# A change to a kernel

A Trainium2 kernel in raw Bass. Each change is traced through the code before it is run; then its result is given, and at the end why.

## The inputs

From the reference program:

~~~python
kernel_name = 'mk_xattn_ffn_d1_seqx_r2_d04bd8'
~~~

The reference program's inputs, by name, type and shape:

~~~text
x: float32 [4, 2048, 512]
ctx_768: float32 [4, 77, 384]
L0_xattn_Wq: float32 [512, 512]
L0_xattn_bq: float32 [512]
L0_xattn_Wk: float32 [384, 512]
L0_xattn_bk: float32 [512]
L0_xattn_Wv: float32 [384, 512]
L0_xattn_bv: float32 [512]
L0_xattn_Wo: float32 [512, 512]
L0_xattn_bo: float32 [512]
L0_ffn_expert_embeddings: float32 [8, 512]
L0_ffn_first_linear: float32 [8, 1024, 512]
L0_ffn_second_linear: float32 [8, 512, 1024]
~~~

## The kernel

This version passes the check below. Parts that the changes do not touch are left out, as marked.

~~~python
from contextlib import ExitStack
import numpy as np
import concourse.bass as bass
from concourse import mybir
F32 = mybir.dt.float32
F16 = mybir.dt.float16
I32 = mybir.dt.int32
U32 = mybir.dt.uint32
ALU = mybir.AluOpType
ACT = mybir.ActivationFunctionType
AX_X = mybir.AxisListType.X
RMAX = bass.bass_isa.ReduceOp.max
P = 128
SLAB = 212832
B, SEQ, D = 4, 2048, 512
N = B * SEQ
T = N // P
TG = 2
NG = T // TG
GW = TG * P
TPB = SEQ // P
CK, NKV, HEADS = 384, 77, 16
GK = 4 * NKV
KALL = HEADS * NKV
NCH = (KALL + P - 1) // P
E, I, CAP = 8, 1024, 1024
EPS = 1e-5
CLAMP = 10000.0
DH = 32
PSC = 1024.0
XT = 9
# ... lines 32 to 38 stand in the diff
RANK = {
# ... lines 40 to 66 stand in the diff
READY = {"l_ctx": 6.0, "l_wk": 6.5, "l_bk": 6.5, "l_bq": 6.5, "l_wq": 12.0, "l_s": 14.0, "l_x": 18.0, "l_wv": 15.0,
         "l_bv": 16.0, "l_bo": 20.0, "l_wo": 24.0, "l_em": 26.0, "c_w": 7.0, "c_kb": 6.5, "c_i": 12.0}
STEP = 0.3
LATENCY = 0.230685
LANDING = 1.6
MOVE = {"l_x": 1.0, "l_s": 1.0, "st_o": 1.0, "st_x": 1.0, "pT": 3.6, "l_w": 7.0, "st_s": 0.4}
SPREAD = {"choose": 2.5, "choose2": 2.5, "rank2": 2.5}
# ... lines 74 to 87 stand in the diff
    def __init__(self):
        self.queues = {n: [] for n in ("pe", "act", "dve", "pool", "sp")}
        self.count = {}
        self.at = {}
        self.seen = {}
        self.tape = None
    def _waits(self, eng, after):
        for key in after:
            if key is None:
                continue
            name, value = self.at[key]
# ... lines 99 to 101 left out
    def do(self, eng, fn, after=(), mark=None):
        if self.tape is not None:
            self.tape[-1].append(("do", eng, fn, mark, 0, list(after)))
            return
        self._waits(eng, after)
        if mark is None:
            self.queues[eng].append(("do", fn, None, 0))
            return
        name = SHARED.get(mark[0], mark[0])
        self.count[name] = self.count.get(name, 0) + 1
        self.at[mark] = (name, self.count[name])
        self.queues[eng].append(("do", fn, name, 1))
    def dma(self, eng, fn, mark, slot=0, after=()):
# ... lines 115 to 120 left out
        self.at[mark] = (name, self.count[name])
# ... lines 122 to 130 left out
def xattn_moe(nc, x, ctxT, wq, bq, wk, bk, wv, bv, wo, bo, embT, w1T, w2T, out, xrow):
    ctx = ExitStack()
    with ctx:
        slab = ctx.enter_context(nc.sbuf_tensor("slab", [P, SLAB], mybir.dt.uint8))
        base = nc.sbuf_base - SLAB
        place = [base]
        def size_of(shape, dt):
            return (int(np.prod(shape[1:])) * (2 if dt == F16 else 4) + 31) // 32 * 32
        def sb(name, shape, dt):
            t = nc.alloc_sbuf_tensor_at(name, shape, dt, offset=place[0])
            place[0] += size_of(shape, dt)
            assert place[0] <= base + SLAB, (name, place[0] - base)
            return t
        identf = sb("identf", [P, P], F32)
        onesh = sb("onesh", [P, P], F16)
# ... lines 146 to 152 stand in the diff
        warm = sb("warm", [P, 2], F32)
        bos = sb("bos", [P, D], F32)
        bqs = sb("bqs", [P, 4], F32)
        bks = sb("bks", [P, 4], F32)
        bqt = sb("bqt", [P, 4], F32)
        scr = sb("scr", [P, 64], F32)
        lim = sb("lim", [P, 8], F32)
        idx = sb("idx", [P, 64], I32)
        acc = sb("acc", [P, 64], F32)
        top = sb("top", [P, 64], F32)
        gix = sb("gix", [P, 64], I32)
# ... lines 164 to 170 left out
        vb = sb("vb", [P, B, 2, len(PAIRS), P], F16)
# ... lines 172 to 184 left out
        sd = sb("sd", [P, SDB, KALL], F32)
# ... lines 186 to 192 left out
        x1 = sb("x1", [P, XO, D], F32)
        x1T = sb("x1T", [P, 2, 4, P], F32)
        oT_end = place[0]
        st6 = sb("st6", [P, 4, 6], F32)
        st6b = sb("st6b", [P, 4, 6], F32)
# ... lines 198 to 207 stand in the diff
        m8 = sb("m8", [P, RMAXN, E], F32)
        ix = sb("ix", [P, RMAXN, E], U32)
        ef = sb("ef", [P, RMAXN, 2], F32)
        dd = sb("dd", [P, RMAXN], F32)
        ex = sb("ex", [P, RMAXN], F32)
        den = sb("den", [P, RMAXN], F32)
        gw = sb("gw", [P, RMAXN, 2], F32)
        vd = sb("vd", [P, RMAXN, 2], F32)
        oh = sb("oh", [P, RMAXN, 2, E], F32)
        mask = sb("mask", [P, RMAXN, E], F16)
        pm = sb("pm", [P, RMAXN, 2, E], F32)
        pk = sb("pk", [P, RMAXN, 2], F32)
        pi = sb("pi", [P, RMAXN, 2], I32)
        hc = sb("hc", [P, 2, RMAXN, 2], I32)
        hcf = sb("hcf", [P, RMAXN, 2], F32)
        stt = sb("stt", [P, 2, RMAXN, XR - D], F32)
        rowf = sb("rowf", [P, 2, RMAXN, 2], F32)
        colf = sb("colf", [P, 2, RMAXN, 2], F32)
        pick = sb("pick", [P, 2, TG, 2, P], F16)
# ... lines 227 to 229 left out
        put = sb("put", [P, 2, TG, 2, 64], F16)
# ... lines 231 to 261 left out
        ps = ctx.enter_context(nc.psum_tensor("ps", [P, 8, 512], F32))
        banks = [ps[:, i, :] for i in range(8)]
        bT, bM = banks[0], banks[7]
        bS, bA = banks[1:5], banks[5:7]
        pl = Plan()
        do, dma = pl.do, pl.dma
        free = {"T": None, "M": None, "S0": ("kf", 3), "S1": ("vf", 3), "A0": None, "A1": None}
# ... lines 269 to 277 left out
        def load_x(t):
# ... lines 279 to 289 left out
        for t in range(2, 4):
            load_x(t)
        dma("sp", lambda e: e.dma_start(bos[:, :], bo.partition_broadcast(P)), ("l_bo",))
        dma("sp", lambda e: e.dma_start(wof[:, :, :], wo.rearrange("(c p) n -> p c n", p=P)), ("l_wo",))
        for t in range(4, XT):
            load_x(t)
        dma("sp", lambda e: e.dma_start(embs[:, :, :], embT.rearrange("(c p) n -> p c n", p=P)), ("l_em",))
# ... lines 297 to 300 left out
        do("pool", lambda e: e.memset(onesh[:, :], 1.0), mark=("c_z", 1))
        do("pool", lambda e: e.affine_select(out=identf[:, :], in_=identf[:, :], compare_op=ALU.not_equal, fill=1.0,
                                             base=0, pattern=[[-1, P]], channel_multiplier=1),
           after=[("c_z", 1)], mark=("c_i", 0))
        do("pool", lambda e: e.memset(onesf[:, :], 1.0), mark=("c_i", 1))
# ... lines 306 to 323 stand in the diff
        def scale_of(n, name, k):
            r, m = scr[:, 10 + n:11 + n], scr[:, 20 + n:21 + n]
            do("dve", lambda e: e.tensor_scalar(m.bitcast(I32), r.bitcast(I32), 0x7F800000, None, ALU.bitwise_and),
               after=[(name, "r")], mark=(name + "m", 0))
            yield
# ... lines 329 to 331 left out
            do("dve", lambda e: e.tensor_scalar(scr[:, 50 + n:51 + n], m, 2.0 ** -k, None, ALU.mult),
# ... lines 333 to 395 left out
        def values_copy(b):
            do("act", lambda e: e.copy(vf[0:NKV, b, :], bS[2 + b % 2][0:NKV, :]), after=[("vmm", b)], mark=("vf", b))
        def values_max():
            do("dve", lambda e: e.tensor_reduce(scr[0:NKV, 2:3], flat3(vf[0:NKV, :, :]), AX_X, ALU.max,
                                                apply_absolute_value=True), after=[("vf", 3), ("s_z", 0)],
               mark=("a_v",))
            yield
            reduce_max(2, "scv", ("a_v",))
        pieces = [(n, c, h, max(NKV * h, P * c), min(NKV * (h + 1), P * (c + 1))) for n, (g, c) in enumerate(PAIRS)
                  for h in range(4 * g, 4 * g + 4)]
        pieces = [piece for piece in pieces if piece[3] < piece[4]]
        places = [(b, *piece) for b in range(B) for piece in pieces]
        vdm = {b: ("l_vb", len(pieces) * (b + 1) - 1) for b in range(B)}
        def values_split():
            yield from scale_of(2, "scv", 4)
            yield from split("v16", flat3(vsh[0:NKV, 0]), flat3(vsh[0:NKV, 1]), flat3(vf[0:NKV, :, :]), sv[0:NKV],
                             [k_sv, ("wq16", "lo")])
        def values_place(k):
            b, n, c, h, lo, hi = places[k]
# ... lines 415 to 421 stand in the diff
            reduce_max(3, "sco", ("a_o",))
        def output_split():
            yield from scale_of(3, "sco", 5)
            yield from split("wo16", flat3(woh[:, 0]), flat3(woh[:, 1]), flat3(wof[:, :, :]), so, [k_so])
        def factors():
            do("dve", lambda e: e.tensor_scalar(lim[:, 0:1], isq, isk, DH ** -0.5, ALU.mult, ALU.mult),
               after=[k_sk, k_sq], mark=("lim", 0))
            yield
            do("dve", lambda e: e.reciprocal(lim[:, 3:4], lim[:, 0:1]), after=[("lim", 0)], mark=("lim", 1))
            yield
            do("dve", lambda e: e.tensor_scalar(lim[:, 1:2], lim[:, 3:4], CLAMP, None, ALU.mult),
               after=[("lim", 1)], mark=("lim", 2))
            do("dve", lambda e: e.tensor_scalar(lim[:, 2:3], lim[:, 3:4], -CLAMP, None, ALU.mult),
               after=[("lim", 1)], mark=("lim", 3))
            do("dve", lambda e: e.tensor_scalar(lim[:, 4:5], lim[:, 0:1], -1.0, None, ALU.mult),
               after=[("lim", 0)], mark=("lim", 5))
        def out_factor():
            do("dve", lambda e: e.tensor_scalar(scr[:, 34:35], isv, iso, 1.0 / PSC, ALU.mult, ALU.mult),
               after=[k_sv, k_so], mark=("lim", 4))
        co = scr[:, 34:35]
        def back(name, t, n, *more):
            return (name, t - n, *more) if t >= n else None
# ... lines 444 to 446 left out
        def ln1_stats(t):
            moments("ln", xs[:, t % 2, :], st6, t, mv1[:, t, :], [("l_s", t)])
        def rsqrt_ops(v, y, h, var, y_out):
            newton = [lambda e: e.tensor_tensor(h, y, y, ALU.mult),
                      lambda e: e.scalar_tensor_tensor(h, h, -0.5, v, ALU.mult, ALU.mult)]
            step = lambda o: [lambda e: e.scalar_tensor_tensor(o, h, 1.5, y, ALU.add, ALU.mult)]
            return [lambda e: e.tensor_scalar(v, var, EPS, None, ALU.add),
# ... lines 454 to 459 stand in the diff
            t0, t1 = x_batch[b]
# ... lines 461 to 476 stand in the diff
               mark=("xb", t))
        def tx(t):
            for k in range(4):
                do("pe", lambda e, k=k: e.transpose(bT[:, k * P:(k + 1) * P], xnf[:, t % 2, k * P:(k + 1) * P],
                                                    identf[:, :]),
                   after=[("n1", t), free["T"], ("c_i", 0)], mark=("tx", t) if k == 3 else None)
            free["T"] = ("xTl", t)
        def tx_hi(t):
            G, j = divmod(t, TG)
            do("act", lambda e: e.copy(xnT[:, G % 2, 0:4, j * P:(j + 1) * P],
                                       bT[:, :].rearrange("p (k n) -> p k n", k=4)),
               after=[("tx", t), back("q", G, 2, 3)], mark=("xTh", t))
        def tx_lo(t):
            G, j = divmod(t, TG)
# ... lines 491 to 500 left out
        def q_mm(G, g):
            n, was = take("A", ("q", G, g))
# ... lines 503 to 511 left out
        def halves(key, hi, src, after, bias=None):
            n = ring[0] % 4
            copy = part[:, n, :]
            was = ring[1 + n]
# ... lines 516 to 521 left out
        def low(key, hi, lo):
            copy = bank_of["half", key]
            do("pool", lambda e: e.tensor_tensor(lo, copy, hi, ALU.subtract), after=[(key[0] + "f", *key[1:])],
               mark=(key[0] + "lo", *key[1:]))
        def q_hi(G, g):
            n = bank_of["q", G, g]
            halves(("q", G, g), qT[:, G % 2, 0, g, :], bA[n][:, 0:GW],
                   [("q", G, g), back("s", TG * G + TG - 1, 2 * TG, 3), ("bqt",)], bqt[:, g:g + 1])
        def q_lo(G, g):
            low(("q", G, g), qT[:, G % 2, 0, g, :], qT[:, G % 2, 1, g, :])
        def s_mm(t, g):
            G, j = divmod(t, TG)
            b, half = t // TPB, g // 2
            for i, (a, c) in enumerate(((0, 0), (0, 1), (1, 0))):
                do("pe", lambda e, a=a, c=c, i=i: e.matmul(
                    bS[g][:, 0:GK], qT[:, G % 2, a, g, j * P:(j + 1) * P],
                    kbv(b, c)[:, g].rearrange("p j k -> p (j k)"), start=(i == 0), stop=(i == 2)),
# ... lines 539 to 579 stand in the diff
        def p_norm(t):
            if t < 2:
                do("pool", lambda e: e.memset(ph[:, t, :, KALL:NCH * P], 0.0),
                   after=[("kb0", 3), ("kb1", 3), ("v16", "lo")], mark=("pz", t))
            do("pool", lambda e: e.tensor_tensor(
                heads(t), heads(t), rr[:, t % 2, :].unsqueeze(2).to_broadcast([P, HEADS, NKV]), ALU.mult),
               after=[("r", t)], mark=("pn", t))
        def p_hi(t):
            do("act", lambda e: e.activation(ph[:, t % 2, 0, 0:KALL], sd[:, t % SDB, :], ACT.Copy, scale=PSC),
               after=[("pn", t), ("pz", 1 if t else 0), back("pT", t, 2)], mark=("phi", t))
        def p_lo(t):
            do("dve", lambda e: e.scalar_tensor_tensor(ph[:, t % 2, 1, 0:KALL], sd[:, t % SDB, :], PSC,
                                                       ph[:, t % 2, 0, 0:KALL], ALU.mult, ALU.subtract),
               after=[("phi", t)], mark=("plo", t))
        def p_T(t):
            G, j = divmod(t, TG)
# ... lines 596 to 599 left out
        def pv_mm(G, g):
            b = G * TG // TPB
            n, was = take("A", ("pv", G, g))
            free[f"A{n}"] = ("of", G, g)
            todo = [(k, c, a, d) for k, (gg, c) in enumerate(PAIRS) if gg == g for a, d in ((0, 0), (0, 1), (1, 0))]
# ... lines 605 to 611 left out
        def o_hi(G, g):
# ... lines 613 to 617 left out
        def o_mm(t):
            G, j = divmod(t, TG)
            n, was = take("A", ("o", t))
# ... lines 621 to 635 left out
        def store_o(t):
            dma("sp", lambda e: e.dma_start(o_t[t], x1[:, t % XO, :]), ("st_o", t), t % XO, after=[("x1", t)])
        def store_x(t):
            dma("sp", lambda e: e.dma_start(xr_t[t][:, 0:D], x1[:, t % XO, :]), ("st_x", t), t % XO,
                after=[("x1", t)])
        def t2(t):
            s = t % XO
            for k in range(4):
                do("pe", lambda e, k=k: e.transpose(bT[:, k * P:(k + 1) * P], x1[:, s, k * P:(k + 1) * P],
                                                    identf[:, :]),
                   after=[("x1", t), free["T"]], mark=("t2", t) if k == 3 else None)
            free["T"] = ("x1T", t)
        def t2_copy(t):
            do("act", lambda e: e.copy(x1T[:, t % 2, :, :].rearrange("p k n -> p (k n)"), bT[:, :]),
               after=[("t2", t), back("lg", t, 2)], mark=("x1T", t))
        def emb_center():
            for k in range(4):
                do("pe", lambda e, k=k: e.matmul(bM[:, 0:E], onesf[:, :], embs[:, k, :], start=(k == 0),
                                                 stop=(k == 3)),
                   after=[("l_em",), ("c_i", 1)], mark=("esum",) if k == 3 else None)
            yield
            do("dve", lambda e: e.tensor_scalar(embm[:, :], bM[:, 0:E], -1.0 / D, None, ALU.mult),
               after=[("esum",)], mark=("embc", 0))
            free["M"] = ("embc", 0)
            yield
            do("dve", lambda e: e.tensor_tensor(embc[:, :, :], embs[:, :, :],
                                                embm[:, :].unsqueeze(1).to_broadcast([P, 4, E]), ALU.add),
               after=[("embc", 0)], mark=("embc", 1))
        r_span = [(sum(RG[:g]), sum(RG[:g + 1])) for g in range(len(RG))]
        span_of = [g for g, n in enumerate(RG) for _ in range(n)]
        def logits(t):
            G = span_of[t]
            j = t - r_span[G][0]
            for k in range(4):
                do("pe", lambda e, k=k: e.matmul(bM[:, E * j:E * (j + 1)], x1T[:, t % 2, k, :], embc[:, k, :],
                                                 start=(k == 0), stop=(k == 3)),
                   after=[("x1T", t), free["M"], ("embc", 1), ("lgc", G - 1) if G else None],
                   mark=("lg", t) if k == 3 else None)
        def choose(G):
            t0, t1 = r_span[G]
            n = t1 - t0
            two = lambda a: a[:, 0:n, :].rearrange("p j k -> p (j k)")
            do("dve", lambda e: e.tensor_copy(lg[:, 0:n, :], bM[:, 0:n * E].rearrange("p (j e) -> p j e", j=n)),
               after=[("lg", t1 - 1), ("sx", G - 1) if G else None], mark=("lgc", G))
            free["M"] = ("lgc", G)
# ... lines 681 to 686 left out
                do("dve", lambda e, j=j: e.max_index(ix[:, j, :], m8[:, j, :], lg[:, j, :]), after=[("m8", G, j)],
                   mark=("ix", G, j))
                if j % 4 == 3:
                    yield
            do("dve", lambda e: e.tensor_tensor(dd[:, 0:n], m8[:, 0:n, 1], m8[:, 0:n, 0], ALU.subtract),
# ... lines 692 to 702 stand in the diff
                                                       stt[:, G % 2, 0:n, 0], ALU.mult, ALU.mult),
               after=after, mark=("n2w", G, "m"))
            yield
            do("act", lambda e: e.activation(ex[:, 0:n], dd[:, 0:n], ACT.Exp), after=[("dd", G, 1)], mark=("ex", G))
            yield
            do("dve", lambda e: e.tensor_copy(ef[:, 0:n, :], ix[:, 0:n, 0:2]), after=[("ix", G, n - 1)],
               mark=("ef", G))
            yield
            do("dve", lambda e: e.tensor_tensor(
# ... lines 712 to 718 stand in the diff
            flat = lambda a: a[:, 0:n, :, :].rearrange("p j k e -> p (j k) e")
            do("dve", lambda e: e.tensor_scalar(den[:, 0:n], ex[:, 0:n], 1.0, None, ALU.add), after=[("ex", G)],
               mark=("den", G))
            yield
            do("dve", lambda e: e.reciprocal(gw[:, 0:n, 0], den[:, 0:n]), after=[("den", G)], mark=("gw", G, 0))
            yield
            do("dve", lambda e: e.tensor_tensor(gw[:, 0:n, 1], gw[:, 0:n, 0], ex[:, 0:n], ALU.mult),
# ... lines 726 to 730 left out
            do("dve", lambda e: e.tensor_tensor(flat(oh), flat(oh), two(vd), ALU.mult),
               after=[("vd", G), ("oh", G, 0)], mark=("oh", G, 1))
            yield
            do("dve", lambda e: e.tensor_tensor(mask[:, 0:n, :], oh[:, 0:n, 0, :], oh[:, 0:n, 1, :], ALU.add),
# ... lines 735 to 740 left out
            t0, t1 = r_span[G]
# ... lines 742 to 744 left out
        def rank(G):
# ... lines 746 to 753 left out
            do("pe", lambda e: e.matmul(pos, onesh[:, :], cumh[:, :].unsqueeze(1).to_broadcast([P, n, E]),
                                        start=False, stop=True),
               after=[("cum", G - 1) if G else ("s_z", 1)], mark=("pos", G))
            free["M"] = ("pm", G, 1)
        def rank2(G):
            t0, t1 = r_span[G]
            n = t1 - t0
            pos = bM[:, 128:128 + n * E].rearrange("p (j e) -> p j e", j=n)
            do("dve", lambda e: e.tensor_reduce(cumr[:, :], mask[:, 0:n, :].rearrange("p j e -> p e j"), AX_X,
                                                ALU.add), after=[("mask", G)], mark=("cumr", G))
            yield
            for k in range(2):
                do("dve", lambda e, k=k: e.tensor_tensor(pm[:, 0:n, k, :], oh[:, 0:n, k, :], pos, ALU.mult),
                   after=[("pos", G), ("gd", G, 1)], mark=("pm", G, k))
            yield
            do("dve", lambda e: e.tensor_tensor(cumh[:, :], cumh[:, :], cumr[:, :], ALU.add),
               after=[("cumr", G), ("pos", G)], mark=("cum", G))
            yield
# ... lines 772 to 778 stand in the diff
            do("dve", lambda e: e.tensor_scalar(hc[:, 0, 0:n, :], pi[:, 0:n, :], 3, None, ALU.arith_shift_right),
               after=[("pi", G)], mark=("hc", G, 0))
            do("dve", lambda e: e.tensor_scalar(hc[:, 1, 0:n, :], pi[:, 0:n, :], 7, None, ALU.bitwise_and),
               after=[("pi", G)], mark=("hc", G, 1))
# ... lines 783 to 804 stand in the diff
            todo = [(j, k) for j in range(TG) for k in range(2)]
# ... lines 806 to 812 stand in the diff
               mark=("acc", G))
            if (G + 1) * TG % TPB == 0 and b < B - 1:
                yield
                do("dve", lambda e: e.tensor_scalar(top[:, :], acc[:, :], 0.0, float(SEQ), ALU.is_gt, ALU.mult),
                   after=[("acc", G)], mark=("top", b))
                yield
                do("dve", lambda e: e.tensor_tensor(acc[:, :], acc[:, :], top[:, :], ALU.add), after=[("top", b)],
                   mark=("up", b))
        def load_w(e, m, *more):
            st, w, n = (stage1, w1T, 4) if m == 1 else (stage2, w2T, 8)
            after = [(f"w{m}lo", e - 1, 3)] if e else (
                [("pv", (B - 1) * TPB // TG - 1, 3), ("s", (B - 1) * TPB - 1, 3)] if m == 1
                else [("s", (B - 1) * TPB - 1, 3), ("q", NG - 1, 3)])
# ... lines 826 to 850 left out
        def prep_split(e, m, k):
# ... lines 852 to 856 left out
            lo = dst[:, 1].rearrange("p c n -> p (c n)")[:, k * 1024:(k + 1) * 1024]
# ... lines 858 to 868 left out
        def stage(name, fn, args, every=0, at=None):
            when = [PERIOD * (a if at else every * n) for n, a in enumerate(at or args)]
            stages.append({"name": name, "fn": fn, "args": args, "when": when, "since": 0.0, "n": 0, "step": 0,
                           "open": [], "missing": None})
        def per(count, parts=1):
            return [(n, i) if parts > 1 else (n,) for n in range(count) for i in range(parts)]
        stage("query_max", query_max, [()])
        stage("query_split", query_split, [()])
        stage("keys_mm", keys_mm, per(4))
        stage("keys_bias", keys_bias, per(4))
        stage("keys_max", keys_max, [()])
        stage("keys_split", keys_split, [()])
        stage("place0", keys_place, [("act", 0, j) for j in range(4)])
        stage("place1", keys_place, [("dve", 1, j) for j in range(4)])
        stage("values_mm", values_mm, per(B))
        stage("values_copy", values_copy, per(B))
        stage("values_max", values_max, [()])
        stage("values_split", values_split, [()])
        stage("output_max", output_max, [()])
        stage("output_split", output_split, [()])
# ... lines 889 to 895 stand in the diff
        for name, fn, count, parts in (
# ... lines 897 to 905 stand in the diff
            stage(name, fn, per(count, parts), (T // count if count <= T and T % count == 0 else TG) / parts)
        stage("load_x", load_x, [(t,) for t in range(XT, T)], at=list(range(T - XT)))
        stage("load_s", load_s, [(t,) for t in range(2, T)], at=list(range(T - 2)))
        stage("store_o", store_o, per(T), 1.0)
        stage("store_x", store_x, per(T), 1.0)
        at_x = [(b,) for b in range(len(XB))]
        stage("rsqrt1", rsqrt1, at_x, at=[x_batch[b][0] for b in range(len(XB))])
        at_r = [(g,) for g in range(len(RG))]
# ... lines 914 to 920 stand in the diff
        for m in (1, 2):
            stage("prep", prep_max, [(0, m)])
            if m == 1:
                stage("prep", prep_scale, [(0, 1)])
                stage("prep", prep_split, [(0, 1, k) for k in range(4)])
# ... lines 926 to 932 stand in the diff
            for _ in made or ():
                segments.append([])
                pl.tape = segments
            pl.tape = None
            return [calls for calls in segments if calls]
        def start(s):
# ... lines 939 to 943 left out
            elif "calls" in s and s["name"] not in banked:
                calls = s["calls"]
            else:
                kept = dict(free), dict(turn), list(ring)
# ... lines 948 to 954 left out
            own, t = set(), s["since"]
# ... lines 956 to 1022 left out
        def turn_x(e, *tiles):
            for s in tiles:
                z = s % 4
                do("act", lambda q, s=s: q.activation(xg[:, s, 0:D], xg[:, s, 0:D], ACT.Identity,
                                                      scale=xg[:, s, D:D + 1], bias=xg[:, s, D + 1:D + 2]),
# ... lines 1028 to 1043 left out
        def ffn1(e, n):
            half, ic = divmod(n, 8)
# ... lines 1046 to 1056 left out
            hi, lo = hT[:, 0, ic, cols], hT[:, 1, ic, cols]
# ... lines 1058 to 1081 left out
        def gscale(e):
            n1, n2 = 4 + e % 2, 6 + e % 2
# ... lines 1084 to 1175 left out
~~~

## The check

Each version is built for the chip and then run in the instruction-level simulator with its race detector on. The run must end, and the outputs must be finite and agree with the reference within bounds. A version can fail by a data race, a semaphore race, a deadlock, NaN or inf, wrong values, a read of memory that it has not written, or a refusal by the build. The simulator fills memory that was never written with NaN and refuses most reads of bytes that still belong to an earlier tile.

## Change 1, to the kernel above

~~~diff
--- before.py
+++ after.py
@@ -32,7 +32,7 @@
 SDB = 3
 XO = 5
 XR = 528
-XB = [2, 2, 4] + [8] * 7
+XB = [2, 2, 4, 8, 16, 16, 16]
 RG = [16, 16, 16, 8, 4, 2, 2]
 RMAXN = 16
 PERIOD = 12.0
@@ -40,27 +40,27 @@
     "query_max": -0.5, "query_split": -2.0, "keys_max": -2.2, "keys_split": 2.0, "place0": 7.94, "place1": 3.0,
     "values_max": 8.0, "values_split": 9.0, "values_place": 19.46, "output_max": 22.0, "output_split": 28.0,
     "factors": 4.0, "out_factor": 29.0, "keys_mm": -2.8, "keys_bias": -2.8, "values_mm": 2.0,
-    "values_copy": 11.32, "emb_center": 30.0, "zero_v": 0.0, "ln1_stats": -6.0,
+    "values_copy": 11.32, "emb_center": 30.0, "zero_v": 0.0, "numbers": 31.0, "ln1_stats": -6.0,
     "rsqrt1": -1.48, "ln1_apply": 12.3, "add_bo": 3.91, "tx": -11.08, "tx_hi": 6.81, "tx_lo": -40.69,
-    "q_mm": 11.74, "q_hi": -27.61, "q_lo": 7.2, "s_mm": 30.8, "s_clip": 98.45, "s_max": 36.48, "s_exp": 43.54,
+    "q_mm": 11.74, "q_hi": -27.61, "q_lo": 7.2, "s_mm": 30.8, "s_max": 36.48,
     "s_sum": 57.1, "p_norm": 56.19, "p_hi": 47.07, "p_lo": 31.07, "p_T": 79.08, "pv_mm": 78.66, "o_hi": 61.49,
     "o_lo": 45.04, "o_mm": 51.6, "residual": 82.42, "t2": 84.06, "t2_copy": 84.13, "logits": 83.12,
     "choose": 92.39, "choose2": 55.18, "rank": 82.9, "rank2": 135.75, "onehot": 149.48, "invert": 149.6, "load_w1": 300.0,
-    "load_w2": 300.0, "prep": 400.0, "s_sub": 28.26, "s_exp0": 33.66, "s_exp1": 33.03, "load_x": 46.92,
+    "load_w2": 300.0, "prep": 400.0, "s_sub": 45.0, "s_min": 40.0, "s_exp": 34.0, "load_x": 46.92,
     "load_s": -8.97, "store_o": 63.03, "store_x": 64.03,
 }
 COST = {
     "ln1_stats": 0.9, "rsqrt1": 0.16, "ln1_apply": 0.82, "add_bo": 1.35, "tx": 0.5, "tx_hi": 0.58,
-    "tx_lo": 0.65, "q_mm": 1.4, "q_hi": 0.87, "q_lo": 0.76, "s_mm": 0.42, "s_clip": 0.84, "s_max": 0.72,
-    "s_exp0": 0.68, "s_exp1": 0.95, "s_sub": 1.25, "s_sum": 0.75, "p_norm": 2.28, "p_hi": 1.2, "p_lo": 1.6, "p_T": 2.8,
+    "tx_lo": 0.65, "q_mm": 1.4, "q_hi": 0.87, "q_lo": 0.76, "s_mm": 0.42, "s_max": 0.45, "s_sub": 0.9, "s_min": 1.45, "s_exp": 1.45,
+    "s_sum": 0.75, "p_norm": 2.28, "p_hi": 1.2, "p_lo": 1.6, "p_T": 2.8,
     "pv_mm": 1.15, "o_hi": 0.78, "o_lo": 0.76, "o_mm": 2.7, "residual": 0.0, "t2": 0.5, "t2_copy": 0.6,
-    "logits": 0.95, "choose": 0.16, "choose2": 0.16, "rank": 0.1, "rank2": 0.16, "onehot": 1.0, "invert": 0.1,
+    "logits": 0.95, "choose": 0.16, "choose2": 0.16, "rank": 0.1, "rank2": 0.16, "onehot": 2.9, "invert": 0.1,
     "place0": 1.45, "place1": 0.6, "query_max": 2.5, "query_split": 0.16, "values_place": 0.5,
     "keys_max": 1.45, "keys_split": 0.16, "values_max": 2.2, "values_split": 0.16, "output_max": 2.3,
-    "output_split": 0.16, "factors": 0.16, "out_factor": 0.16, "prep": 1.6245, "emb_center": 0.5, "zero_v": 11.2,
+    "output_split": 0.16, "factors": 0.16, "out_factor": 0.16, "prep": 1.6245, "emb_center": 0.5, "zero_v": 2.9, "numbers": 0.2,
     "keys_mm": 2.3, "keys_bias": 0.5, "values_mm": 3.9, "values_copy": 0.55,
 }
-DUR = {"acc": 0.16, "x1": 0.7, "l2s": 0.7, "l2a": 0.12, "mx": 0.72, "nb": 0.16, "r": 0.17, "st_o": 0.45, "st_x": 0.45, "l_x": 0.45,
+DUR = {"acc": 0.16, "raw": 0.72, "mx": 0.16, "pick": 0.29, "put": 0.27, "nwp": 0.25, "n2p": 0.25, "x1": 0.7, "l2s": 0.7, "l2a": 0.12, "r": 0.17, "st_o": 0.45, "st_x": 0.45, "l_x": 0.45,
        "l_s": 0.45, "st_s": 0.5, "scqr": 0.5, "sckr": 0.5, "scvr": 0.5, "scor": 0.5, "lns": 0.7, "lna": 0.12,
        "wq16hi": 2.0, "wq16lo": 2.35, "k16hi": 1.25, "k16lo": 1.45, "v16hi": 2.0, "v16lo": 2.35, "wo16hi": 2.0,
        "wo16lo": 2.35, "l_w": 0.6}
@@ -74,14 +74,14 @@
 EACH = {"rsqrt1", "choose", "choose2", "rank", "rank2", "invert"}
 PAIRS = [(g, c) for g in range(4) for c in range(GK * g // P, (GK * (g + 1) - 1) // P + 1)]
 SHARED = {s: name for name, streams in {
-    "v_setup": "c_kb s_z a_q scqm bqt a_k sckm a_v scvm a_o scom lim embc",
+    "v_setup": "own c_kb s_z a_q scqm bqt a_k sckm a_v scvm a_o scom lim embc",
     "p_setup": "c_z c_i c_w c_vb",
     "v_route": "lgc m8 ix n2w dd ef oh den gw vd mask gd cumr pm cum pk pi hc hcf row sx",
     "v_stats": "lns lna l2s l2a nw nwr1 acc top up idx",
     "v_weights": "w1a w1x w1s w1lo w2a w2x w2s w2lo gs gt",
     "a_weights": "w1hi w2hi",
     "p_weights": "w1r w2r",
-    "t_setup": "kmm vmm esum",
+    "t_setup": "num kmm vmm esum",
     "a_setup": "kf kb vf",
 }.items() for s in streams.split()}
 class Plan:
@@ -146,7 +146,8 @@
         trih = sb("trih", [P, P], F16)
         iota = sb("iota", [P, P], F32)
         local = sb("local", [P, TPB], F32)
-        loi = sb("loi", [P, TPB], I32)
+        lneg = sb("lneg", [P, TPB], F32)
+        own = sb("own", [P, TPB], F32)
         embs = sb("embs", [P, 4, E], F32)
         embc = sb("embc", [P, 4, E], F32)
         embm = sb("embm", [P, E], F32)
@@ -198,10 +199,9 @@
         mv1 = sb("mv1", [P, T, 2], F32)
         mv2 = sb("mv2", [P, T, 2], F32)
         rs1, nm1 = mv1[:, :, 1], mv1[:, :, 0]
-        nw = sb("nw", [P, 2, 8], F32)
+        nw = sb("nw", [P, 2, RMAXN], F32)
         nw2 = sb("nw2", [P, 3, RMAXN], F32)
         mx = sb("mx", [P, 2, HEADS], F32)
-        nb = sb("nb", [P, 2, HEADS // 2], F32)
         sm = sb("sm", [P, 2, HEADS], F32)
         rr = sb("rr", [P, 2, HEADS], F32)
         lg = sb("lg", [P, RMAXN, E], F32)
@@ -306,18 +306,31 @@
         do("pool", lambda e: e.affine_select(out=trih[:, :], in_=onesh[:, :], compare_op=ALU.is_ge, fill=0.0,
                                              base=0, pattern=[[1, P]], channel_multiplier=-1), mark=("c_i", 2))
         do("pool", lambda e: e.memset(orow[:, :], 1.0), mark=("c_i", 3))
-        do("pool", lambda e: e.iota(iota[:, :], [[1, P]], base=0, channel_multiplier=0,
-                                    allow_small_or_imprecise_dtypes=True), mark=("c_i", 4))
-        do("pool", lambda e: e.iota(loi[:, :], [[-P, TPB]], base=SEQ, channel_multiplier=-1), mark=("c_i", 5))
-        do("pool", lambda e: e.tensor_copy(local[:, :], loi[:, :]), after=[("c_i", 5)], mark=("c_i", 6))
         do("pool", lambda e: e.memset(stt[:, :, :, :].rearrange("p a b c -> p (a b c)"), 0.0), mark=("c_i", 7))
         do("dve", lambda e: e.memset(scr[:, :], 0.0), mark=("s_z", 0))
         do("dve", lambda e: e.memset(cumh[:, :], 0.0), mark=("s_z", 1))
         do("dve", lambda e: e.memset(acc[:, :], 0.0), mark=("s_z", 2))
         do("dve", lambda e: e.memset(kb[:, :, :, :, :].rearrange("p b a g n -> p (b a g n)"), 0.0), mark=("c_kb",))
-        def zero_v():
-            do("pool", lambda e: e.memset(vb[:, :, :, :, :].rearrange("p a b c k -> p (a b c k)"), 0.0),
-               mark=("c_vb",))
+        def zero_v(b):
+            do("pool", lambda e: e.memset(vb[:, b].rearrange("p a c k -> p (a c k)").bitcast(F32), 0.0),
+               mark=("c_vb", b))
+        def numbers():
+            do("pe", lambda e: e.matmul(bM[:, 0:P], onesh[:, :], trih[:, :], start=True, stop=True),
+               after=[free["M"], ("c_i", 2)], mark=("num", 0))
+            do("pe", lambda e: e.matmul(bM[:, P:P + TPB], trih[:, :], onesh[:, 0:TPB], start=True, stop=True),
+               mark=("num", 1))
+            free["M"] = ("own", 1)
+            yield
+            do("dve", lambda e: e.tensor_scalar(iota[:, :], bM[:, 0:P], -1.0, None, ALU.add), after=[("num", 1)],
+               mark=("own", 0))
+            do("dve", lambda e: e.tensor_scalar(own[:, :], bM[:, P:P + TPB], -1.0, SEQ + 1.0, ALU.mult, ALU.add),
+               after=[("num", 1)], mark=("own", 1))
+            yield
+            do("dve", lambda e: e.scalar_tensor_tensor(local[:, :], iota[:, 0:TPB], -float(P), own[:, :], ALU.mult,
+                                                       ALU.add), after=[("own", 1)], mark=("own", 2))
+            yield
+            do("dve", lambda e: e.tensor_scalar(lneg[:, :], local[:, :], -1.0, None, ALU.mult), after=[("own", 2)],
+               mark=("own", 3))
         def reduce_max(n, name, read):
             do("pool", lambda e: e.partition_all_reduce(scr[:, 10 + n:11 + n], scr[:, n:n + 1], P, RMAX),
                after=[read, ("s_z", 0)], mark=(name, "r"))
@@ -415,7 +428,7 @@
             dma("act" if b == 0 and k % 2 else "sp", lambda e: e.dma_start(
                 vb[lo - P * c:hi - P * c, b, :, n, (h % 4) * DH:(h % 4) * DH + DH],
                 vsh[lo - NKV * h:hi - NKV * h, :, b, h * DH:(h + 1) * DH]), ("l_vb", k), b,
-                after=[("v16", "lo"), ("c_vb",)])
+                after=[("v16", "lo"), ("c_vb", b)])
         def output_max():
             amax(3, flat3(wof[:, :, :]), [("l_wo",), ("s_z", 0)], ("a_o",))
             yield
@@ -454,6 +467,11 @@
                     lambda e: e.tensor_scalar(y.bitcast(I32), v.bitcast(I32), 1, None, ALU.arith_shift_right),
                     lambda e: e.tensor_scalar(y.bitcast(I32), y.bitcast(I32), -1.0, float(0x5F3759DF), ALU.mult,
                                               ALU.add)] + 2 * (newton + step(y)) + newton + step(y_out)
+        def rsqrt_pool(v, y, h, y_out):
+            step = lambda o: [lambda e: e.tensor_tensor(h, y, y, ALU.mult), lambda e: e.tensor_tensor(h, h, v, ALU.mult),
+                              lambda e: e.tensor_scalar(h, h, -0.5, 1.5, ALU.mult, ALU.add),
+                              lambda e: e.tensor_tensor(o, h, y, ALU.mult)]
+            return 2 * step(y) + step(y_out)
         x_batch = [(sum(XB[:b]), sum(XB[:b + 1])) for b in range(len(XB))]
         batch_of = [b for b, n in enumerate(XB) for _ in range(n)]
         def rsqrt1(b):
@@ -461,16 +479,30 @@
             n = t1 - t0
             after = [("lna", t1 - 1)]
             y = rs1[:, t0:t1]
-            for i, fn in enumerate(rsqrt_ops(nw[:, 0, 0:n], y, nw[:, 1, 0:n], mv1[:, t0:t1, 1], y)):
-                do("dve", fn, after=after, mark=("nw", b, i))
+            v, h, mean = nw[:, 0, 0:n], nw[:, 1, 0:n], mv1[:, t0:t1, 0]
+            ops = rsqrt_ops(v, y, h, mv1[:, t0:t1, 1], y)
+            for i, fn in enumerate(ops[0:3] if b > 2 else ops):
+                do("dve", fn, after=after + ([norm_of(t0 - 1)] if b else []), mark=("nw", b, i))
                 after = [("nw", b, i)]
                 yield
-            do("dve", lambda e: e.scalar_tensor_tensor(nm1[:, t0:t1], mv1[:, t0:t1, 0], -1.0, y, ALU.mult, ALU.mult),
-               after=after, mark=("nwr1", b))
+            if b <= 2:
+                do("dve", lambda e: e.scalar_tensor_tensor(mean, mean, -1.0, y, ALU.mult, ALU.mult),
+                   after=after, mark=("nwr1", b))
+                return
+            do("pool", lambda e: e.tensor_scalar(mean, mean, -1.0, None, ALU.mult), after=after, mark=("nwp", b, 0))
+            yield
+            for i, fn in enumerate(rsqrt_pool(v, y, h, y)):
+                do("pool", fn, after=after, mark=("nwp", b, i + 1))
+                after = [("nwp", b, i + 1)]
+                yield
+            do("pool", lambda e: e.tensor_tensor(mean, mean, y, ALU.mult), after=after, mark=("nwp", b, 13))
+        def norm_of(t):
+            b = batch_of[t]
+            return ("nwp", b, 13) if b > 2 else ("nwr1", b)
         def ln1_apply(t):
             do("act", lambda e: e.activation(xnf[:, t % 2, :], xt[:, t % XT, :], ACT.Identity,
                                              scale=rs1[:, t:t + 1], bias=nm1[:, t:t + 1]),
-               after=[("nwr1", batch_of[t]), ("l_x", t), back("tx", t, 2)], mark=("n1", t))
+               after=[norm_of(t), ("l_x", t), back("tx", t, 2)], mark=("n1", t))
         def add_bo(t):
             src = xt[:, t % XT, :]
             do("pool", lambda e: e.tensor_tensor(src, src, bos[:, :], ALU.add), after=[("n1", t), ("l_bo",)],
@@ -539,41 +571,36 @@
                    after=[("qlo", G, g), free[f"S{half}"] if g % 2 == 0 else None, ("kb0", 3), ("kb1", 3)],
                    mark=("s", t, g) if i == 2 else None)
             free[f"S{half}"] = ("cl", t, half)
-        def s_clip(t, half):
-            do("dve", lambda e: e.tensor_scalar(
-                sd[:, t % SDB, 2 * GK * half:2 * GK * (half + 1)].rearrange("p (g k) -> p g k", g=2),
-                ps[:, 1 + 2 * half:3 + 2 * half, 0:GK], lim[:, 2:3], lim[:, 1:2], ALU.max, ALU.min),
-               after=[("s", t, 2 * half + 1), back("plo", t, SDB), ("lim", 3)], mark=("cl", t, half))
         def heads(t):
             return sd[:, t % SDB, :].rearrange("p (h k) -> p h k", h=HEADS)
+        def scores(half):
+            return ps[:, 1 + 2 * half:3 + 2 * half, 0:GK].rearrange("p g (j k) -> p g j k", j=4)
+        def four(a):
+            return a.rearrange("p (g j) -> p g j", g=2)
         def s_max(t, half):
-            hs = slice(8 * half, 8 * half + 8)
-            do("dve", lambda e: e.tensor_reduce(mx[:, t % 2, hs], heads(t)[:, hs, :], AX_X, ALU.max),
-               after=[("cl", t, half), back("sub", t, 2) if half == 0 else None], mark=("mx", t, half))
-            if half:
-                yield
-                do("dve", lambda e: e.tensor_scalar(nb[:, t % 2, :], mx[:, t % 2, hs], lim[:, 4:5], None, ALU.mult),
-                   after=[("mx", t, 1), back("e", t, 2, 1), ("lim", 5)], mark=("nb", t))
-        def s_sub(t):
-            do("pool", lambda e: e.tensor_tensor(heads(t)[:, 0:8, :], heads(t)[:, 0:8, :],
-                                                 mx[:, t % 2, 0:8].unsqueeze(2).to_broadcast([P, 8, NKV]),
-                                                 ALU.subtract), after=[("mx", t, 0)], mark=("sub", t))
-        def s_exp0(t):
-            low = heads(t)[:, 0:8, :].rearrange("p h k -> p (h k)")
-            do("act", lambda e: e.activation(low, low, ACT.Exp, scale=lim[:, 0:1]), after=[("sub", t)],
-               mark=("e", t, 0))
-        def s_exp1(t):
-            for h in range(8, HEADS):
-                do("act", lambda e, h=h: e.activation(
-                    heads(t)[:, h, :], heads(t)[:, h, :], ACT.Exp, scale=lim[:, 0:1],
-                    bias=nb[:, t % 2, h - 8:h - 7]), after=[("nb", t)], mark=("e", t, 1) if h == HEADS - 1 else None)
-                if h == 11:
-                    yield
+            raw, top8 = ps[:, 1 + 2 * half, 320:328], mx[:, t % 2, 8 * half:8 * half + 8]
+            do("dve", lambda e: e.tensor_reduce(four(raw), scores(half), AX_X, ALU.max),
+               after=[("s", t, 2 * half + 1)], mark=("raw", t, half))
+            yield
+            do("dve", lambda e: e.tensor_scalar(top8, raw, lim[:, 2:3], lim[:, 1:2], ALU.max, ALU.min),
+               after=[("raw", t, half), back("cl", t, 2, half), ("lim", 3)], mark=("mx", t, half))
+        def s_sub(t, half):
+            do("dve", lambda e: e.scalar_tensor_tensor(
+                sd[:, t % SDB, 2 * GK * half:2 * GK * (half + 1)].rearrange("p (g j k) -> p g j k", g=2, j=4),
+                scores(half), lim[:, 2:3],
+                four(mx[:, t % 2, 8 * half:8 * half + 8]).unsqueeze(3).to_broadcast([P, 2, 4, NKV]),
+                ALU.max, ALU.subtract), after=[("mx", t, half), back("plo", t, SDB)], mark=("cl", t, half))
+        def s_min(t):
+            do("pool", lambda e: e.tensor_scalar(sd[:, t % SDB, :], sd[:, t % SDB, :], 0.0, None, ALU.min),
+               after=[("cl", t, 1)], mark=("low", t))
+        def s_exp(t):
+            do("act", lambda e: e.activation(sd[:, t % SDB, :], sd[:, t % SDB, :], ACT.Exp, scale=lim[:, 0:1]),
+               after=[("low", t)], mark=("e", t))
         def s_sum(t):
             for half in range(2):
                 hs = slice(8 * half, 8 * half + 8)
                 do("dve", lambda e, hs=hs: e.tensor_reduce(sm[:, t % 2, hs], heads(t)[:, hs, :], AX_X, ALU.add),
-                   after=[("e", t, half)], mark=("sm", t, half))
+                   after=[("e", t)], mark=("sm", t, half))
                 yield
             do("dve", lambda e: e.reciprocal(rr[:, t % 2, :], sm[:, t % 2, :]), after=[("sm", t, 1), back("pn", t, 2)],
                mark=("r", t))
@@ -692,11 +719,17 @@
                after=[("m8", G, n - 1)], mark=("dd", G, 0))
             yield
             after = [("l2a", t1 - 1), back("st_s", G, 2), ("c_i", 7)]
-            for i, fn in enumerate(rsqrt_ops(nw2[:, 0, 0:n], nw2[:, 1, 0:n], nw2[:, 2, 0:n], mv2[:, t0:t1, 1],
-                                             stt[:, G % 2, 0:n, 0])):
+            v, y, h, o = nw2[:, 0, 0:n], nw2[:, 1, 0:n], nw2[:, 2, 0:n], stt[:, G % 2, 0:n, 0]
+            ops = rsqrt_ops(v, y, h, mv2[:, t0:t1, 1], o)
+            for i, fn in enumerate(ops[0:3] if n == RMAXN else ops):
                 do("dve", fn, after=after, mark=("n2w", G, i))
                 after = [("n2w", G, i)]
                 yield
+            if n == RMAXN:
+                for i, fn in enumerate(rsqrt_pool(v, y, h, o)):
+                    do("pool", fn, after=after, mark=("n2p", G, i))
+                    after = [("n2p", G, i)]
+                    yield
             do("dve", lambda e: e.tensor_tensor(dd[:, 0:n], dd[:, 0:n], stt[:, G % 2, 0:n, 0], ALU.mult),
                after=after + [("dd", G, 0)], mark=("dd", G, 1))
             do("dve", lambda e: e.scalar_tensor_tensor(stt[:, G % 2, 0:n, 1], mv2[:, t0:t1, 0], -1.0,
@@ -712,7 +745,7 @@
                 oh[:, 0:n, :, :].rearrange("p j k e -> p (j k) e"),
                 iota[:, 0:E].unsqueeze(1).to_broadcast([P, 2 * n, E]),
                 two(ef).unsqueeze(2).to_broadcast([P, 2 * n, E]), ALU.is_equal),
-               after=[("ef", G), ("c_i", 4)], mark=("oh", G, 0))
+               after=[("ef", G), ("own", 0)], mark=("oh", G, 0))
         def choose2(G):
             n = RG[G]
             two = lambda a: a[:, 0:n, :].rearrange("p j k -> p (j k)").unsqueeze(2).to_broadcast([P, 2 * n, E])
@@ -772,7 +805,7 @@
             do("dve", lambda e: e.tensor_reduce(pk[:, 0:n, :], pm[:, 0:n, :, :], AX_X, ALU.add),
                after=[("pm", G, 1)], mark=("pk", G))
             yield
-            was = ("put", r_span[G - 2][1] - 1, 1) if G > 1 else None
+            was = ("put", r_span[G - 2][1] // TG - 1, TG - 1) if G > 1 else None
             do("dve", lambda e: e.tensor_scalar(pi[:, 0:n, :], pk[:, 0:n, :], -1.0, None, ALU.add),
                after=[("pk", G)], mark=("pi", G))
             yield
@@ -783,22 +816,34 @@
             yield
             do("dve", lambda e: e.tensor_copy(hcf[:, 0:n, :], hc[:, 1, 0:n, :]), after=[("hc", G, 1)],
                mark=("hcf", G))
-            do("dve", lambda e: e.tensor_copy(rowf[:, G % 2, 0:n, :], hc[:, 0, 0:n, :]), after=[("hc", G, 0), was],
+            do("dve", lambda e: e.tensor_scalar(rowf[:, G % 2, 0:n, :], hc[:, 0, 0:n, :], -1.0, None, ALU.mult), after=[("hc", G, 0), was],
                mark=("row", G))
             yield
-            do("dve", lambda e: e.scalar_tensor_tensor(colf[:, G % 2, 0:n, :], ef[:, 0:n, :], 8.0, hcf[:, 0:n, :],
-                                                       ALU.mult, ALU.add), after=[("hcf", G)], mark=("sx", G))
-        def onehot(t):
-            G, j = divmod(t, TG)
-            R = span_of[t]
-            row, col = rowf[:, R % 2, t - r_span[R][0], :], colf[:, R % 2, t - r_span[R][0], :]
-            for k in range(2):
-                do("pool", lambda e, k=k: e.tensor_scalar(pick[:, G % 2, j, k, :], iota[:, :], row[:, k:k + 1],
-                                                          None, ALU.is_equal),
-                   after=[("sx", span_of[t]), back("inv", G, 2), ("esum",), ("c_i", 6)], mark=("pick", t, k))
-                do("pool", lambda e, k=k: e.tensor_scalar(put[:, G % 2, j, k, :], iota[:, 0:64], col[:, k:k + 1],
-                                                          local[:, t % TPB:t % TPB + 1], ALU.is_equal, ALU.mult),
-                   mark=("put", t, k))
+            do("dve", lambda e: e.scalar_tensor_tensor(colf[:, G % 2, 0:n, :], ef[:, 0:n, :], -8.0, hcf[:, 0:n, :],
+                                                       ALU.mult, ALU.subtract), after=[("hcf", G)], mark=("sx", G))
+        def onehot(G):
+            t0 = TG * G
+            R = span_of[t0]
+            j0 = t0 - r_span[R][0]
+            for j in range(TG):
+                row, col = rowf[:, R % 2, j0 + j, :], colf[:, R % 2, j0 + j, :]
+                for k in range(2):
+                    do("act", lambda e, j=j, k=k, row=row: e.activation(pick[:, G % 2, j, k, :], iota[:, :], ACT.Abs,
+                                                                        bias=row[:, k:k + 1]),
+                       after=[("sx", R), back("inv", G, 2), ("own", 3), ("esum",)], mark=("pick", G, j, k))
+                    do("act", lambda e, j=j, k=k, col=col: e.activation(put[:, G % 2, j, k, :], iota[:, 0:64], ACT.Abs,
+                                                                        bias=col[:, k:k + 1]),
+                       mark=("put", G, j, k))
+                yield
+            wide = pick[:, G % 2].rearrange("p j k n -> p (j k n)")
+            do("act", lambda e: e.activation(wide, wide, ACT.Relu, scale=-1.0, bias=1.0),
+               after=[("pick", G, TG - 1, 1)], mark=("pick", G))
+            yield
+            for j in range(TG):
+                two, n = put[:, G % 2, j].rearrange("p k n -> p (k n)"), (t0 + j) % TPB
+                do("act", lambda e, two=two, n=n: e.activation(two, two, ACT.Relu, scale=lneg[:, n:n + 1],
+                                                               bias=local[:, n:n + 1]),
+                   after=[("put", G, j, 1)], mark=("put", G, j))
         def invert(G):
             b = G * TG // TPB
             slots = bM[:, 256:320]
@@ -806,7 +851,7 @@
             for i, (j, k) in enumerate(todo):
                 do("pe", lambda e, i=i, j=j, k=k: e.matmul(slots, pick[:, G % 2, j, k, :], put[:, G % 2, j, k, :],
                                                            start=(i == 0), stop=(i == len(todo) - 1)),
-                   after=[("put", TG * G + j, k), free["M"]], mark=("inv", G) if i == len(todo) - 1 else None)
+                   after=[("pick", G), ("put", G, TG - 1), free["M"]], mark=("inv", G) if i == len(todo) - 1 else None)
             free["M"] = ("acc", G)
             do("dve", lambda e: e.tensor_tensor(acc[:, :], slots, acc[:, :], ALU.add),
                after=[("inv", G), ("s_z", 2), ("acc", G - 1) if G else None, ("up", b - 1) if b else None],
@@ -889,7 +934,8 @@
         stage("factors", factors, [()])
         stage("out_factor", out_factor, [()])
         stage("emb_center", emb_center, [()])
-        stage("zero_v", zero_v, [()])
+        stage("zero_v", zero_v, per(B), at=[max(0, TPB * b - 20) for b in range(B)])
+        stage("numbers", numbers, [()])
         stage("values_place", values_place, [(k,) for k in range(len(places))],
               at=[0.0 if b == 0 else TPB * b - 13 + 10.0 * (k % len(pieces)) / len(pieces)
                   for k, (b, *_) in enumerate(places)])
@@ -897,9 +943,8 @@
                 ("ln1_stats", ln1_stats, T, 1), ("ln1_apply", ln1_apply, T, 1),
                 ("add_bo", add_bo, T, 1), ("tx", tx, T, 1), ("tx_hi", tx_hi, T, 1), ("tx_lo", tx_lo, T, 1),
                 ("q_mm", q_mm, NG, 4), ("q_hi", q_hi, NG, 4), ("q_lo", q_lo, NG, 4), ("s_mm", s_mm, T, 4),
-                ("s_clip", s_clip, T, 2), ("s_max", s_max, T, 2),
-                ("s_sub", s_sub, T, 1), ("s_exp0", s_exp0, T, 1),
-                ("s_exp1", s_exp1, T, 1), ("s_sum", s_sum, T, 1), ("p_norm", p_norm, T, 1),
+                ("s_max", s_max, T, 2), ("s_sub", s_sub, T, 2), ("s_min", s_min, T, 1), ("s_exp", s_exp, T, 1),
+                ("s_sum", s_sum, T, 1), ("p_norm", p_norm, T, 1),
                 ("p_hi", p_hi, T, 1), ("p_lo", p_lo, T, 1), ("p_T", p_T, T, 1), ("pv_mm", pv_mm, NG, 4),
                 ("o_hi", o_hi, NG, 4), ("o_lo", o_lo, NG, 4), ("o_mm", o_mm, T, 1), ("residual", residual, T, 1),
                 ("t2", t2, T, 1), ("t2_copy", t2_copy, T, 1), ("logits", logits, T, 1)):
@@ -914,7 +959,7 @@
         ends = [r_span[g][1] - 1 for g in range(len(RG))]
         for name, fn in (("choose", choose), ("choose2", choose2), ("rank", rank), ("rank2", rank2)):
             stage(name, fn, at_r, at=ends)
-        stage("onehot", onehot, per(T), at=[t + RG[span_of[t]] for t in range(T)])
+        stage("onehot", onehot, per(NG), at=[t + RG[span_of[t]] for t in range(TG - 1, T, TG)])
         stage("invert", invert, per(NG), at=[t + RG[span_of[t]] for t in range(TG - 1, T, TG)])
         stage("load_w1", load_w, [(0, 1)])
         stage("load_w2", load_w, [(0, 2)])
@@ -926,7 +971,7 @@
         moved = [0.0]
         clock = {n: 0.0 for n in ("pe", "act", "dve", "pool", "sp")}
         ready = {mark: READY.get(mark[0], 5.0) for mark in pl.at}
-        banked = {"q_mm", "pv_mm", "o_mm", "tx", "t2", "logits", "rank", "choose", "q_hi", "o_hi", "s_mm", "emb_center", "invert"}
+        banked = {"q_mm", "pv_mm", "o_mm", "tx", "t2", "logits", "rank", "choose", "q_hi", "o_hi", "s_mm", "emb_center", "invert", "numbers"}
         def record(s):
             pl.tape = segments = [[]]
             made = s["fn"](*s["args"][s["n"]])
~~~

### Trace

1. Hunks in order.
- XB: `[2, 2, 4, 8, 16, 16, 16]`.
- RANK, COST, DUR: scheduler names and numbers.
- SHARED: `own` joins `v_setup` (DVE), `num` joins `t_setup` (PE).
- Buffers: `loi` and `nb` go, `lneg` and `own` come, `nw` widens to 16.
- `zero_v(b)`: `vb` per batch, as F32. `numbers`: `bM[:, 0:144]`, `iota`, `own`, `local`, `lneg`.
- `rsqrt_pool`, `rsqrt1`, `norm_of`: `mv1` and `nw` on DVE and Pool.
- Scores: `s_max`, `s_sub`, `s_min`, `s_exp` on banks 1 to 4, `mx`, `sd`.
- `choose`: Newton rounds on Pool for n = 16.
- `rank2`: negated `rowf`, `colf`. `onehot`: ACT, per group, into `pick`, `put`. `invert`: new waits.
- Stage tables and `banked`.

2. Batches: 2+2+4+8+16+16+16 = 64 = T. The widest is 16, and `nw` is `[P, 2, RMAXN]`. Space: `loi` 64 bytes becomes two of 64 (+64), `nw` 64 to 128 (+64), `nb` 64 removed. The net growth is 64 bytes. The total cannot be formed because many allocations are left out.

3. `numbers`. `trih` is 1 where column >= partition. The first matmul, `onesh.T @ trih`, gives column n the value n+1; minus 1, that is n. The second, `trih.T @ onesh`, gives partition p the value p+1, and `own` = 2049-(p+1) = 2048-p. `local` = -128j + 2048 - p, as the removed integer iota gave. At j=15, p=127 it is 1; at j=0, p=0 it is 2048. The second `start=True` clears bits in bank 7 and leaves data, as the Trainium skill's PSUM page says, so columns 0 to 127 survive. `("c_i", 2)` follows `c_z` on one Pool semaphore, so `onesh` is written.

4. Does `emb_center` collide with `numbers` in bank 7? Its matmul waits for `("l_em",), ("c_i", 1)` and not for `free["M"]`. If `emb_center` comes first, `numbers` takes `free["M"]` = `("embc", 0)` and is ordered. If `numbers` comes first, the embedding matmul lacks a direct wait on `("own", 1)`. Ranks 30.0 and 31.0 favour the first order; READY 26.0 for `l_em` against 12.0 for `c_i` allows the second. In that case PE has a long stretch of work between them that may wait on later DVE instructions, which would order it transitively. The selection code is left out, so this remains possible and unproved. Logits wait for `embc` and for the current `free["M"]`.

5. Row normalisation. Batch 0 stays on DVE: twelve ops and `nwr1`. For batch 3 (tiles 8 to 15), DVE makes v, the shift and the seed (`ops[0:3]`); Pool negates the mean as `nwp 0`, runs 3×4 ops as `nwp 1..12`, then multiplies as 13. Each step is h=y², h=hv, h=1.5-0.5h, y=hy, which is Newton. From `nwp 1` on, consecutive Pool operations wait on one another, which meets the Q7 warning of the Trainium skill's GPSIMD page. The last waits for mark 12, whose count includes mark 0.

6. Can batch 4 overwrite `nw` while Pool uses it for batch 3? Every DVE op takes `[norm_of(t0 - 1)]`, here `("nwp", 3, 13)`. That closes it; batches 5 and 6 follow the same form. `ln1_apply(t)` waits on `norm_of(t)`, which covers scale and bias. Must statistics for tiles 16 to 31 depend on `ln1_apply(16)`? They read `xs`, a two-slot stream separate from `xt`, and the printed lines give no edge back. No cycle appears.

7. Scores, t=0, half=0. `raw` is `ps[:, 1, 320:328]`; scores occupy 0:308 in banks 1 and 2, so there is no overlap. It waits for `("s", 0, 1)`. The reduction reads 2×4×77 and writes 8 fp32 words, a legal VectorE PSUM write. The clamp waits for `raw` and `("lim", 3)`, then writes `mx`. `s_sub` has one PSUM tensor input and `mx` in SBUF, which the one-PSUM-input rule allows. Its patterns are written with three free dimensions; the printed lines do not give this opcode's exact encoding.

8. Could PE's next tile meet those reads? `free[f"S{half}"] = ("cl", t, half)`, and `cl` is now the last read of that pair; `raw` and `mx` precede it through waits. So tile 1 half 0 enters only then, while half 1 uses banks 3 and 4. For t=2, `mx[0]` is guarded by `back("cl", t, 2, half)`. For t=3, `sd[0]` is guarded by `back("plo", t, SDB)` on both halves. At t=63 the same edges name 61 and 60.

9. Values: min(max(s,lo)-clip(max),0). A score above hi gives a positive difference, cut to 0; one below lo becomes lo. This equals clipping before subtraction. `s_min` waits for `("cl", t, 1)`, whose DVE count includes half 0; `s_exp` waits for `low`; both sums wait for `("e", t)`. The printed readers of removed `sub` and `nb` are gone. `lim[:, 0:1]` reaches ACT through mx, cl and low.

10. `choose(0)`, n=16: DVE does three ops, Pool twelve. The first DVE op waits for `c_i 7` and, from G=2, `st_s`; Pool inherits this through `n2w 2`. `dd` waits for the last `n2p`, so DVE cannot refill `nw2` too early. Spans of 8, 4 and 2 stay on DVE.

11. `onehot`: `pick` becomes |n-row|, then Relu(1-x): 1 only at equality. `put` becomes |n-col|, then local-local·x; local >= 1, so every mismatch is <= 0 and becomes 0. With col = 8e + low three bits, the negated form `-8*ef - hcf` is right, and 2048 is exact in F16. Abs and Relu fit ScalarE, with `[P,1]` F32 scale and bias.

12. Ordering there: the first ACT op waits for `sx`, `inv(G-2)`, `own 3` and `esum`; later writes follow on the ACT FIFO, and each Relu waits for its Abs marks. `invert` waits for `("pick", G)` and `("put", G, 1)`; the latter's count includes j=0. For `rowf` reuse, G=2 waits for `put(7,1)`: span 0 ends at tile 16, group 7. G=6 refers to span 4, ending at 60, group 29. Both exist, and all span lengths are even. `colf` follows that wait on DVE.

13. `zero_v(b)`: `vb[:, b]` is contiguous F16 with an even count, so an F32 view covers the bytes. The placement DMA waits for `("c_vb", b)`. Starts 0, 0, 12 and 28 precede placements at 0, 3, 19 and 35. Memory shared with `vb` in omitted allocations cannot be judged.

14. Weighing: no certain fault follows. The possible one met first is the missing `free["M"]` wait in `emb_center`, a race if its order and intervening waits are unlucky. Smaller doubts are the slab's 64 bytes and the three-dimensional `s_sub`. The riskiest new access, `raw` inside a live score bank, is closed by `free[f"S{half}"] = ("cl", t, half)`. The forecast is a pass.

Verdict before the run: it passes the check (chance of passing: 69 in 100).

### Result

The version failed with a data race.

~~~text
PsumBankConflict: PSUM bank conflict (core 0): DVE READ(ps) and the earlier PE WRITE(ps) both use PSUM bank 7, partitions 0-31, and nothing orders them: the earlier instruction is PE instruction #34 and engine DVE is only synchronized with PE instructions through #14.
Prior Instruction I-6042 :  PE Matmult out=[dt.float32@ps_set+3584:[[4096, 128], [1, 8]]] in=[dt.float32@embs_56_set+24:[[32, 128], [1, 8]], dt.float32@onesf_121_set:[[128, 128], [1, 128]]] start_tensor_calc=False stop_tensor_calc=True tile_size=(128, 128) tile_position=(0, 0)  update:S[t_setup]++1
Current Instruction I-15800 : DVE TensorScalarPtr wait:S[t_setup]>=14 out=[dt.float32@iota_52_set:[[128, 128], [1, 128]]] in=[dt.float32@ps_set+3584:[[4096, 128], [1, 128]], -1] op0=AluOpType.add reverse0=False op1=AluOpType.bypass reverse1=False apply_transpose=False is_tensor_scalar_addr=False is_scalar_tensor_tensor=False is_tensor_tensor_scan=False negate_second_output=False  update:S[v_setup]++1
~~~

## Trying a fix

Step 4's second order occurred: `emb_center`'s matmul, PE #34 in bank 7, passed while DVE's `iota` read, waiting only for `t_setup>=14`, knew PE through #14. Its matmuls need `free["M"]`, then `("own", 1)`; other printed bank-7 users already take that wait or a later one.

~~~diff
--- before.py
+++ after.py
@@ -680,5 +680,5 @@
                 do("pe", lambda e, k=k: e.matmul(bM[:, 0:E], onesf[:, :], embs[:, k, :], start=(k == 0),
                                                  stop=(k == 3)),
-                   after=[("l_em",), ("c_i", 1)], mark=("esum",) if k == 3 else None)
+                   after=[("l_em",), ("c_i", 1), free["M"]], mark=("esum",) if k == 3 else None)
             yield
             do("dve", lambda e: e.tensor_scalar(embm[:, :], bM[:, 0:E], -1.0 / D, None, ALU.mult),
~~~

With `numbers` first, the embedding matmuls wait for `("own", 1)`, which follows both DVE reads of bank 7. With `emb_center` first, the entry is None and `numbers` waits for `("embc", 0)`. No cycle arises, since `own` needs only `num`. The left-out scheduler must accept a mark not yet issued, as `logits` already requires. A later fault hidden by this early stop, in the scores or `onehot`, remains the main risk. Chance of passing: 79 in 100.

The patched version passed the check.

The run confirms that the added `free["M"]` wait builds, runs without deadlock and cures the reported conflict; it was not run on a chip. The failed run had `numbers` first; the order that the patched run took is not printed. The wait gives up the overlap of the embedding matmuls, and of any PE work queued behind them, with the `iota` and `own` reads. That the entry is None with `emb_center` first is read from the initial `free`; lines left out could set it earlier. "other printed bank-7 users already take that wait or a later one" guesses for `rank`: its printed `pos` matmul lists only `("cum", G - 1)` or `("s_z", 1)`, and the lines before it are left out.

## Why change 1 failed

The rule, from the message, is that two engines' accesses to one PSUM bank and its partitions must be ordered. Before the change no `numbers` stage used `bM`, and the printed `logits` wait for `("embc", 1)`.

A chip would be at risk too. The Trainium skill's PSUM page says overlapping TensorE writes and VectorE reads of one bank and quadrant raise an error and mostly corrupt the read. If the embedding matmuls land before the `iota` read without overlapping it, the first E = 8 columns of the numbers are overwritten, and `iota[:, 0:E]` feeds the expert one-hot.

The trace in hindsight. Step 4 found the exact pair, then left it open: "PE has a long stretch of work between them that may wait on later DVE instructions, which would order it transitively." No such wait was quoted. Step 4 itself noted READY 26.0 for `l_em` against 12.0 for `c_i`, which allows the counting matmuls first, the order that the message shows. The message's "nothing orders them" shows that the intervening PE work supplied no order to that read. Step 14 then called the missing wait only possible and forecast a pass.

Step 4 was right on the other order: `record` runs `emb_center` to its end, so `free["M"]` is already `("embc", 0)` when `numbers` is recorded after it.

The patched version removes the fault of step 4.

To carry over. When a change adds a new user of a shared PSUM bank, check that each existing access to the same bank and partitions by another engine is ordered against the new one, by a wait or a chain of waits, in every order that the scheduler may pick. A work stretch that "may" order the pair closes nothing until the specific wait or chain of waits is quoted.
